# Extra PE warm-up matmuls in the opening slots of the main loop, written to a different PSUM bank

A Trainium2 kernel in raw Bass, reviewed for correctness before it was run.

## The reference

~~~python
import numpy as np
import jax
import jax.numpy as jnp
def _softmax(x, axis=-1):
    return jax.nn.softmax(x, axis=axis)
def _gelu(x):
    return jax.nn.gelu(x, approximate=True)
def _silu(x):
    return jax.nn.silu(x)
def _sigmoid(x):
    return jax.nn.sigmoid(x)
def _layernorm(x, axis=-1, eps=1e-05):
    m = jnp.mean(x, axis=axis, keepdims=True)
    v = jnp.var(x, axis=axis, keepdims=True)
    return (x - m) / jnp.sqrt(v + eps)
def _scatter_add(tgt, idx, src, axis=0):
    return tgt.at[idx].add(src)
def _segment_sum(src, seg, n):
    return jax.ops.segment_sum(src, seg, n)
kernel_name = 'mk_seq_preln_d1_jaxref_r4_fe9ed5'
def setup_inputs(seed: int=0):
    np.random.seed(seed)
    _w = jnp.asarray
    def _L0_attn_setup():
        import jax, jax.numpy as jnp
        import numpy as np
        MODEL_DIM = 256
        NUM_HEADS = 16
        HEAD_DIM = MODEL_DIM // NUM_HEADS
        WINDOW_SIZE = 64
        BATCH = 1
        SEQ_LEN = 1024
        def local_causal_bias(seq_len, window_size, dtype):
            i = jnp.arange(seq_len)[:, None]
            j = jnp.arange(seq_len)[None, :]
            allowed = (j <= i) & (j > i - window_size)
            neg_inf = jnp.array(-jnp.inf, dtype=dtype)
            return jnp.where(allowed, jnp.array(0.0, dtype=dtype), neg_inf)
        key = jax.random.key(seed)
        k_h, k_q, k_k, k_v, k_o = jax.random.split(key, 5)
        s = 1.0 / np.sqrt(MODEL_DIM)
        hidden = jax.random.normal(k_h, (BATCH, SEQ_LEN, MODEL_DIM), dtype=jnp.float32)
        Wq = jax.random.normal(k_q, (MODEL_DIM, MODEL_DIM), dtype=jnp.float32) * s
        Wk = jax.random.normal(k_k, (MODEL_DIM, MODEL_DIM), dtype=jnp.float32) * s
        Wv = jax.random.normal(k_v, (MODEL_DIM, MODEL_DIM), dtype=jnp.float32) * s
        Wo = jax.random.normal(k_o, (MODEL_DIM, MODEL_DIM), dtype=jnp.float32) * s
        return {'hidden': hidden, 'Wq': Wq, 'Wk': Wk, 'Wv': Wv, 'Wo': Wo}
    _L0_attn_in = _L0_attn_setup()
    def _L0_ffn_setup():
        import jax, jax.numpy as jnp
        import numpy as np
        EPS = 1e-05
        def _quantize(W):
            gamma = jnp.mean(jnp.abs(W))
            return jnp.clip(jnp.round(W / (gamma + EPS)), -1.0, 1.0)
        key = jax.random.key(seed)
        k_x, k_w1, k_b1, k_w2, k_b2 = jax.random.split(key, 5)
        n_embd = 256
        d_ff = 4 * n_embd
        B, S = (4, 1024)
        bound1 = 1.0 / np.sqrt(n_embd)
        bound2 = 1.0 / np.sqrt(d_ff)
        x = jax.random.normal(k_x, (B, S, n_embd), dtype=jnp.float32)
        W1 = jax.random.uniform(k_w1, (d_ff, n_embd), jnp.float32, -bound1, bound1)
        b1 = jax.random.uniform(k_b1, (d_ff,), jnp.float32, -bound1, bound1)
        W2 = jax.random.uniform(k_w2, (n_embd, d_ff), jnp.float32, -bound2, bound2)
        b2 = jax.random.uniform(k_b2, (n_embd,), jnp.float32, -bound2, bound2)
        return {'x': x, 'W1': W1, 'b1': b1, 'W2': W2, 'b2': b2}
    _L0_ffn_in = _L0_ffn_setup()
    _d = {'L0_attn_hidden': _L0_attn_in['hidden'], 'L0_attn_Wq': _L0_attn_in['Wq'], 'L0_attn_Wk': _L0_attn_in['Wk'], 'L0_attn_Wv': _L0_attn_in['Wv'], 'L0_attn_Wo': _L0_attn_in['Wo'], 'L0_ffn_W1': _L0_ffn_in['W1'], 'L0_ffn_b1': _L0_ffn_in['b1'], 'L0_ffn_W2': _L0_ffn_in['W2'], 'L0_ffn_b2': _L0_ffn_in['b2']}
    _x0 = _d['L0_attn_hidden']
    _d['L0_attn_hidden'] = jax.random.normal(jax.random.fold_in(jax.random.key(seed), 1), (4, 2048, 256), dtype=_x0.dtype)
    del _x0
    return _d
def reference(L0_attn_hidden, L0_attn_Wq, L0_attn_Wk, L0_attn_Wv, L0_attn_Wo, L0_ffn_W1, L0_ffn_b1, L0_ffn_W2, L0_ffn_b2):
    def _L0_attn_ref(hidden, Wq, Wk, Wv, Wo):
        import jax, jax.numpy as jnp
        import numpy as np
        MODEL_DIM = 256
        NUM_HEADS = 16
        HEAD_DIM = MODEL_DIM // NUM_HEADS
        WINDOW_SIZE = 64
        BATCH = 1
        SEQ_LEN = 1024
        def local_causal_bias(seq_len, window_size, dtype):
            i = jnp.arange(seq_len)[:, None]
            j = jnp.arange(seq_len)[None, :]
            allowed = (j <= i) & (j > i - window_size)
            neg_inf = jnp.array(-jnp.inf, dtype=dtype)
            return jnp.where(allowed, jnp.array(0.0, dtype=dtype), neg_inf)
        B, S, D = hidden.shape
        def proj(x, W):
            y = jnp.einsum('bsd,ed->bse', x, W)
            return y.reshape(B, S, NUM_HEADS, HEAD_DIM).transpose(0, 2, 1, 3)
        q = proj(hidden, Wq)
        k = proj(hidden, Wk)
        v = proj(hidden, Wv)
        scale = 1.0 / np.sqrt(HEAD_DIM)
        bias = local_causal_bias(S, WINDOW_SIZE, hidden.dtype)
        scores = jnp.einsum('bhqd,bhkd->bhqk', q, k) * scale + bias
        attn = jax.nn.softmax(scores, axis=-1)
        out = jnp.einsum('bhqk,bhkd->bhqd', attn, v)
        out = out.transpose(0, 2, 1, 3).reshape(B, S, D)
        return jnp.einsum('bsd,ed->bse', out, Wo)
    def _L0_ffn_ref(x, W1, b1, W2, b2):
        import jax, jax.numpy as jnp
        import numpy as np
        EPS = 1e-05
        def _quantize(W):
            gamma = jnp.mean(jnp.abs(W))
            return jnp.clip(jnp.round(W / (gamma + EPS)), -1.0, 1.0)
        Wq1 = _quantize(W1)
        Wq2 = _quantize(W2)
        h = jax.nn.relu(jnp.einsum('bsd,fd->bsf', x, Wq1) + b1)
        out = jnp.einsum('bsf,df->bsd', h, Wq2) + b2
        return out
    x = L0_attn_hidden
    x = x + _L0_attn_ref(_layernorm(x, axis=-1), L0_attn_Wq, L0_attn_Wk, L0_attn_Wv, L0_attn_Wo)
    x = x + _L0_ffn_ref(_layernorm(x, axis=-1), L0_ffn_W1, L0_ffn_b1, L0_ffn_W2, L0_ffn_b2)
    return x
_drawn_inputs = setup_inputs
def setup_inputs(seed=0):
    import zlib
    import numpy as np
    out = dict(_drawn_inputs(seed))
    spreads = {}
    factors = {'L0_ffn_b1': 22.137, 'L0_ffn_b2': 64.0}
    for name, (base, spread) in spreads.items():
        noise = np.random.default_rng([zlib.crc32(name.encode()), seed]).standard_normal(out[name].shape)
        drawn = base * np.exp(spread * noise) if base else spread * noise
        out[name] = jnp.asarray(drawn.astype(out[name].dtype))
    for name, factor in factors.items():
        out[name] = (out[name] * factor).astype(out[name].dtype)
    return out
~~~

## The kernel before

This version passed the check below.

Parts that the change does not touch are left out, as marked.

~~~python
import concourse.bass as bass
from concourse import mybir
from contextlib import ExitStack
TOK, D, F = 8192, 256, 1024
CH = 512
NCH = TOK // CH
PER_BATCH = 2048 // CH
NQ = NCH * 16
NEG = -1e30
BIG = 61440.0
NX = 6
PARTS = ((0, 0), (1, 0), (0, 1))
WS = 256.0
V_LATE = 10
A_T, A_Q, A_K, A_V = (1, 2), (5, 14), (6, 15), (10, 13)
A_STATS, A_RSTD, A_NORM = (-24, -14), -12, (-7, -6)
N_STATS, N_RSTD, N_NORM = ((-14, 1, 11), (-13, 2, 17)), (-12, 3, 21), ((-5, 7, 23), (-3, 9, 22))
Q_DMA, K_DMA, V_DMA, A_CARRY = (7, 20), (15, 22), 17, 1
C_WO, C_STATS, C_RSTD = (8, 11), (10, 14), (12, 16)
C_T, C_F, C_Y = (12, 17), (14, 20), (18, 25)
OUT_DMA, X_DMA = (23, 29), 36
X_LATE = (8, 17, 25)
PV_LAG, O_ADD, O_SPLIT = 8, 9, 15
R_INV, R_PARK, R_WIDEN, R_MUL = 9, 10, 11, 13
L_MAX, L_EXP, L_TURN, L_PART = 0, 1, 2, 3
NP = 3
V_CLEAR = (15, 18, 22, 26)
W_ABS, W_TERNARY, W_FOLD = (1, 2, 3, 4), (6, 8, 10, 12, 14, 16, 18, 20), (15, 16, 17, 18, 19, 20)
SLOTS = range(-44, NQ + 48)
def chunk_at(n, pos, first):
    c, r = divmod(n - pos, 16)
    c += first
    return c if r == 0 and 0 <= c < NCH else None
def stage_a(n, pos):
    return chunk_at(n, pos, 1)
def norm_at(n, pos, front):
    c = stage_a(n, pos)
    return 1 + front.index(n) if n in front else c if c == 0 or c and c > len(front) else None
def v_at(n, t):
    c = stage_a(n, A_V[t])
    return c if t else 1 if n == V_LATE else None if c == 1 else c
def spread(n, pos, soonest):
    c = stage_a(n, pos)
    return 0 if n == soonest - 16 else c or None
def stage_c(n, pos):
    return chunk_at(n, pos, -1)
def pair_at(n, lag):
    h, r = divmod(n - lag, 8)
    return divmod(h, 2) if r == 0 and 0 <= h < 2 * NCH else None
def group_at(n, lag):
    g, r = divmod(n - lag, 4)
    return g if r == 0 and 0 <= g < 4 * NCH else None
def values_at(n, lag):
    return 0 if n == lag + 2 else group_at(n, lag) or None
def _turns():
    pos = {("C", "wo0"): C_WO[0], ("C", "wo1"): C_WO[1]}
    for h in range(2):
        pos["C", f"t{h}"] = C_T[h]
        pos["C", f"y{h}"] = C_Y[h]
        for f in range(4):
            pos["C", f"f{h}{f}"] = C_F[h] + f
    for i, p in enumerate((A_T[0], A_T[1], A_Q[0], A_K[0], A_V[0], A_V[1], A_Q[1], A_K[1])):
        pos["A", i] = p
    order = [(V_LATE if (stage, c, name) == ("A", 1, 4) else 16 * (c + (1 if stage == "C" else -1)) + p, stage == "A", i, stage, c, name)
             for c in range(NCH) for i, ((stage, name), p) in enumerate(pos.items())]
    turn, holder, nxt = {}, {}, 0
    for slot, _, _, stage, c, name in sorted(order):
        nxt = nxt + 1 if slot >= W_FOLD[5] + 2 else (nxt + 1) % 2
        bank = 4 + nxt % 4
        if stage == "A" and c == 0 and 2 <= name < 6:
            bank = name - 2
        turn[stage, c, name] = bank, holder.get(bank)
        holder[bank] = stage, c, name
    names = [key[1:] for key in turn if key[0] == "C"]
    split = [key for key in names if key[1][0] in "tf"]
    return turn, {key: i for i, key in enumerate(names)}, {key: i for i, key in enumerate(split)}
TURN, USE, SPLIT = _turns()
def build(nc, x_d, wq_d, wk_d, wv_d, wo_d, w1_d, b1_d, w2_d, b2_d, identf_d, maskf_d, smask_d, kmask_d, out_d):
    f32, f16, b16 = mybir.dt.float32, mybir.dt.float16, mybir.dt.bfloat16
    ALU, ACT, AX = mybir.AluOpType, mybir.ActivationFunctionType, mybir.AxisListType
    x_t = x_d.rearrange("b s d -> (b s) d").rearrange("(c t p) d -> c p t d", p=128, t=4)
    out_t = out_d.rearrange("b s d -> (b s) d").rearrange("(c t p) d -> c p t d", p=128, t=4)
    with ExitStack() as ctx:
        def sb(name, shape, dt):
            return ctx.enter_context(nc.sbuf_tensor(name, shape, dt))
        def sem(name):
            return ctx.enter_context(nc.semaphore(name))
        identf = sb("identf", [128, 128], f32)
        identb = sb("identb", [128, 128], b16)
        maskf = sb("maskf", [128, 384], b16)
        mhalf = sb("mhalf", [128, 4], f32)
        onesf = sb("onesf", [128, 128], f32)
        ones = sb("ones", [128, 256], f16)
        wT = {n: [sb(f"w{n}{p}", [128, 2, 256], f16) for p in "hl"] for n in "qkvo"}
        w1T = sb("w1T", [128, 2, F], f16)
        w1L = sb("w1L", [128, F], f16)
        w2T = sb("w2T", [128, 8, D], f16)
        fold = [sb(f"fold{i}", [128, 128], f16) for i in range(4)]
        identh = sb("identh", [128, 128], f16)
        bp = sb("bp", [128, F + D], f16)
        xs = [sb(f"x{i}", [128, 4, D], f32) for i in range(NX)]
        xnA = sb("xnA", [128, 4, D], f32)
        xnC = sb("xnC", [128, 2, D], f32)
        xTA = [sb(f"xTA{p}", [128, 2, 512], f16) for p in "hl"]
        xTC = [sb(f"xTC{p}", [128, 2, 256], f16) for p in "hl"]
        stA = sb("stA", [128, 4, 6], f32)
        stC = sb("stC", [128, 2, 6], f32)
        mvA = sb("mvA", [128, 4, 3], f32)
        mvC = sb("mvC", [128, 2, 3], f32)
        veA = sb("veA", [128, 4], f32)
        veC = sb("veC", [128, 2], f32)
        meanA = sb("meanA", [128, 4], f32)
        meanC = sb("meanC", [128, 2], f32)
        shiftA = [sb(f"shiftA{i}", [128, 4], f32) for i in range(2)]
        shiftC = [sb(f"shiftC{i}", [128, 2], f32) for i in range(2)]
        rstdA = [sb(f"rstdA{i}", [128, 4], f32) for i in range(2)]
        rstdC = [sb(f"rstdC{i}", [128, 2], f32) for i in range(2)]
        qst = [sb(f"qs{t}", [128, 2, CH], f16) for t in range(2)]
        kst = [[sb(f"kst{b}{t}", [128, 2, 64 + CH], f16) for t in range(2)] for b in range(2)]
        qbd = [sb(f"qbd{t}", [128, 2, 4, 128, 4], f16) for t in range(2)]
        qm = sb("qm", [128, 2, 4, 128, 4], f16)
        ks = [sb(f"k{g}", [128, 1 + g // 2, 64 + CH], f16) for g in range(4)]
        kw = [sb(f"kw{g}", [128, 16, 96], f16) for g in range(2)]
        vd = sb("vd", [128, 4, 2, 4, 16, 4], f16)
        vb = [sb(f"vb{i}", [128, 4, 4, 2, 4, 16, 4], f16) for i in range(3)]
        pr = [sb(f"p{i}", [128, 384], f32) for i in range(NP)]
        pt = [sb(f"pt{i}", [128, 384], f32) for i in range(3)]
        negm = [sb(f"negm{i}", [128, 4], f32) for i in range(4)]
        rsum = [sb(f"rsum{t}", [128, 2, 4, 4], f32) for t in range(2)]
        rden = [sb(f"rden{t}", [128, 2, 32], f32) for t in range(2)]
        rturn = [sb(f"rturn{t}", [128, 2, 32], f32) for t in range(2)]
        rwide = [sb(f"rwide{t}", [128, CH], f32) for t in range(2)]
        th = [sb(f"th{i}", [128, 1600], f16) for i in range(2)]
        tl = [sb(f"tl{i}", [128, 1600], f16) for i in range(2)]
        osum = sb("osum", [128, 2, CH], f32)
        ohalf = sb("ohalf", [64, CH], f32)
        oT = [sb(f"oT{p}", [128, 2, CH], f16) for p in "hl"]
        hT = [sb(f"hT{p}", [128, 8, CH // 2], f16) for p in "hl"]
        gpart = sb("gpart", [128, 2, 2], f32)
        gsum = sb("gsum", [128, 2], f32)
        thr = sb("thr", [128, 2], f32)
        nthr = sb("nthr", [128, 2], f32)
        parked = [nc.dram_tensor(f"parked{t}", (2, 128, 32), f32, kind="Internal").ap() for t in range(2)]
        banks = [ctx.enter_context(nc.psum_tensor(f"ps{i}", [128, 512], f32)) for i in range(8)]
        sbank, pvbank, cbank = banks[0:3], banks[3], banks[6:8]
        d_x = [sem(f"d_x{i}") for i in range(NX)]
        d_xb, d_id, d_m, d_b = sem("d_xb"), sem("d_id"), sem("d_m"), sem("d_b")
        d_w = {n: sem(f"d_w{n}") for n in "qkvo12"}
        d_q = [sem(f"d_q{t}") for t in range(2)]
        d_k = [sem(f"d_k{g}") for g in range(4)]
        d_v = [sem(f"d_v{b}") for b in range(3)]
        d_out = [sem(f"d_out{i}") for i in range(2)]
        d_p, d_r = ([sem(f"{n}{t}") for t in range(2)] for n in ("d_p", "d_r"))
        s_sc, s_pv, s_a, s_c = sem("s_sc"), sem("s_pv"), sem("s_a"), sem("s_c")
        s_wp, s_tp, s_gt, s_fp = sem("s_wp"), sem("s_tp"), sem("s_gt"), sem("s_fp")
        s_mx, s_rd, s_rt, s_on, s_tr = sem("s_mx"), sem("s_rd"), sem("s_rt"), sem("s_on"), sem("s_tr")
        s_alo, s_cdv, s_osum = sem("s_alo"), sem("s_cdv"), sem("s_osum")
        s_stA, s_agA, s_mvA, s_xnA = sem("s_stA"), sem("s_agA"), sem("s_mvA"), sem("s_xnA")
        s_stC, s_agC, s_mvC, s_xnC = sem("s_stC"), sem("s_agC"), sem("s_mvC"), sem("s_xnC")
        s_const, s_wlo, s_fc = sem("s_const"), sem("s_wlo"), sem("s_fc")
        s_xn0 = sem("s_xn0")
        s_gs, s_thr, s_tb, s_td = sem("s_gs"), sem("s_thr"), sem("s_tb"), sem("s_td")
        s_fe = sem("s_fe")
        s_ex, s_ahi, s_chi = sem("s_ex"), sem("s_ahi"), sem("s_chi")
        s_oc, s_whi, s_abs, s_mask = sem("s_oc"), sem("s_whi"), sem("s_abs"), sem("s_mask")
        s_lo, s_powA, s_rsA, s_powC, s_rsC = (
            sem("s_lo"), sem("s_powA"), sem("s_rsA"), sem("s_powC"), sem("s_rsC"))
        s_car, s_oh, s_ol, s_hp = sem("s_car"), sem("s_oh"), sem("s_ol"), sem("s_hp")
        d_s, d_km, s_zk, s_zm, s_kw = sem("d_s"), sem("d_km"), sem("s_zk"), sem("s_zm"), sem("s_kw")
        s_bz, s_bh, s_bias, s_zq, s_zv = sem("s_bz"), sem("s_bh"), sem("s_bias"), sem("s_zq"), sem("s_zv")
        nat = {n: xs[2 + i // 2][:, 2 * (i % 2):2 * (i % 2) + 2, :] for i, n in enumerate("qkvo")}
        n1, n2 = (vb[2][:, 2 * i:2 * i + 2].rearrange("p m a b c d e -> p (m a b c d e)").bitcast(f32) for i in range(2))
        junk = [hT[i // 2][:, 4 * (i % 2):4 * (i % 2) + 4, :].rearrange("p a b -> p (a b)") for i in range(4)]
        n1, n2 = n1.rearrange("p (a b) -> p a b", b=256), n2.rearrange("p (a b) -> p a b", b=1024)
        smask, kmask = pr[0][:, 0:256].bitcast(f16), pr[0][:, 256:304].bitcast(f16)
        bt = (hT[0][:, :, :].rearrange("p a b -> p (a b)").bitcast(f32), hT[1][:, 0:2, :].rearrange("p a b -> p (a b)").bitcast(f32))
        below = hT[1][:, 4:8, :].rearrange("p a b -> p (a b)").bitcast(f32)
        def by_four(bank):
            return bank[:, :].rearrange("p (b q) -> p q b", b=4)
        def a_bank(c, w):
            return banks[TURN["A", c, w - 8 * c][0]]
        def c_bank(c, name):
            return banks[TURN["C", c, name][0]]
        def place_k(e, c, t, groups=(0, 1)):
            e.wait_ge(s_alo, 8 * c + 4 + 4 * t)
            if c >= 1:
                e.wait_ge(s_car, 2 * (c - 1) + t + 1)
            else:
                e.wait_ge(s_zk, 1)
                e.wait_ge(s_kw, 2)
            for g in (2 * t + i for i in groups):
                if c >= 1:
                    e.wait_ge(s_sc, 16 * (c - 1) + 4 * g + 4)
                w, src = 64 + CH, kst[c % 2][t][:, :, :].tensor
                row = 64 * (g % 2) * 2 * w
                if t:
                    e.dma_start(ks[g][:, :, :].rearrange("p m n -> p (m n)"),
                                bass.AP(tensor=src, offset=row, ap=[[2 * w, 64], [0, 2], [1, 2 * w]])).then_inc(d_k[g], 16)
                else:
                    e.dma_start(ks[g][:, 0, :], bass.AP(tensor=src, offset=row, ap=[[2 * w, 64], [0, 2], [1, w]])
                                ).then_inc(d_k[g], 16)
                    e.dma_start(bass.AP(tensor=kw[g][:, :, :].tensor, offset=0, ap=[[2 * 1536, 64], [1, 1536]]),
                                bass.AP(tensor=src, offset=row + w, ap=[[2 * w, 64], [32, 16], [1, 96]])).then_inc(d_k[g], 16)
        def place_q(e, c, t, heads=((0, 1, 2, 3), (0, 1, 2, 3), (0, 1, 2, 3))):
            if c >= 1:
                e.wait_ge(s_sc, 16 * (c - 1) + 8 * t + 8)
            else:
                e.wait_ge(s_zq, 1)
            for (to, v), hs in zip(((qbd[t], 0), (qm, 0), (qbd[t], 1)), heads):
                if to is qm and t == 1:
                    continue
                if to is qm and c == 0:
                    e.wait_ge(s_zm, 1)
                e.wait_ge((s_ahi, s_alo)[v], 8 * c + 3 + 4 * t)
                for h in hs:
                    e.dma_start(bass.AP(tensor=to[:, :, :, :, :].tensor, offset=(32 * h + v) * 4096 + 128 * h,
                                        ap=[[2 * 4096, 16], [512, 8], [1, 128]]),
                                qst[t][32 * h:32 * h + 32, v, :]).then_inc(d_q[t], 16)
        NQD, NKD = (12, 8), (2, 1)
        block = ctx.enter_context(nc.Block())
        @block.sync
        def _(e):
            def place_v(c, m):
                b = c % 3
                e.wait_ge(s_alo, 8 * c + 6)
                e.wait_ge(s_zv, min(c, 2) + 1)
                if c >= 3:
                    e.wait_ge(s_pv, 4 * (c - 1))
# ... lines 229 to 372 left out
        def _(e):
# ... lines 374 to 398 left out
            def weights(ws):
                for w in ws:
                    n, t = "qkvo"[w // 2], w % 2
                    e.wait_ge(s_wp, w + 1)
                    hi, src = wT[n][0][:, t, :], banks[4 + w % 4][:, 0:256]
                    if n == "v":
                        hi, src = hi.rearrange("p (a g) -> p g a", g=4), src.rearrange("p (g a) -> p g a", g=4)
# ... lines 406 to 413 left out
            def fold_w1(j):
                cols = slice(512 * (j % 2), 512 * (j % 2) + 512)
                dst = (w1T[:, 0, cols], w1L[:, cols], w1T[:, 1, cols])[j // 2]
                e.wait_ge(s_fp, j + 1)
                e.activation(dst, cbank[0][:, :], ACT.Copy).then_inc(s_fe, 1)
            def exps(n):
                p, m, bank = pr[n % NP], negm[n % 4], sbank[n % 3]
# ... lines 421 to 545 left out
        def _(e):
            def consts():
                e.memset(mhalf[:, :], -0.5).then_inc(s_const, 1)
                e.memset(mvA[:, :, 2:3], 1e-5)
                e.memset(onesf[:, :], 1.0)
                e.memset(ones[:, :], 1.0).then_inc(s_const, 1)
                e.memset(mvC[:, :, 2:3], 1e-5)
                for t in range(2):
# ... lines 554 to 566 left out
            def weights(ws):
                for w in ws:
                    n, t, bank = "qkvo"[w // 2], w % 2, banks[4 + w % 4]
                    hi, lo, src = wT[n][0][:, t, :], wT[n][1][:, t, :], bank[:, 0:256]
                    if n == "v":
# ... lines 572 to 583 left out
            def thresholds():
                e.wait_ge(s_gt, 1)
                e.tensor_scalar(thr[:, :], cbank[0][:, 0:2], 1.0 / (D * F), 1e-5, ALU.mult, ALU.add).then_inc(s_thr, 1)
                e.wait_ge(s_thr, 1)
                e.tensor_scalar(nthr[:, :], thr[:, :], -0.5, None, ALU.mult).then_inc(s_thr, 1)
# ... lines 589 to 591 left out
            def ternary(j):
                bank, k = cbank[(j + 1) % 2 if j < 4 else 1], j // 4
                if j < 4:
                    dst = w1T[:, j // 2, (j % 2) * 512:(j % 2) * 512 + 512]
# ... lines 596 to 604 left out
            def biggest(n):
# ... lines 606 to 608 left out
                e.tensor_reduce(negm[n % 4][:, :], sbank[n % 3][:, 0:384].rearrange("p (a b) -> p a b", b=96),
                                AX.X, ALU.max, negate=True).then_inc(s_mx, 1)
            def inverse(c, t):
                e.wait_ge(s_ex, 16 * c + 8 * t + 8)
# ... lines 613 to 635 left out
            def a_aggr(c):
# ... lines 637 to 642 left out
                e.wait_ge(s_agA, c + 1)
                e.tensor_reduce(meanA[:, :], mvA[:, :, 0:1], AX.X, ALU.max, negate=True)
                e.tensor_reduce(veA[:, :], mvA[:, :, 1:3], AX.X, ALU.add).then_inc(s_mvA, 1)
            def a_t(c, k):
# ... lines 647 to 680 left out
            def c_stats(c, u):
# ... lines 682 to 691 left out
                e.wait_ge(s_agC, h + 1)
                e.tensor_reduce(meanC[:, :], mvC[:, :, 0:1], AX.X, ALU.max, negate=True)
                e.tensor_reduce(veC[:, :], mvC[:, :, 1:3], AX.X, ALU.add).then_inc(s_mvC, 1)
            def c_t(c, h):
# ... lines 696 to 757 left out
                    if c is not None:
                        a_v(c, t)
                if n == A_NORM[0] - 16:
                    first_norm()
                for u in range(2):
                    c = norm_at(n, A_STATS[u], N_STATS[u])
                    if c is not None:
                        a_stats(c, u)
                        if u:
                            a_aggr(c)
                    c = stage_c(n, C_STATS[u])
                    if c is not None:
                        c_stats(c, u)
        @block.tensor
        def _(e):
            def weights(ws):
                for w in ws:
                    n, t, bank = "qkvo"[w // 2], w % 2, banks[4 + w % 4]
                    e.wait_ge(d_w[n], 32 if n == "q" else 16)
                    if w >= 4:
                        e.wait_ge(s_wlo, w - 3)
                    for c in range(2):
                        ins = e.transpose(bank[:, c * 128:(c + 1) * 128], nat[n][:, c, t * 128:(t + 1) * 128],
                                          identf[:, :])
                    ins.then_inc(s_wp, 1)
            def mean():
                e.wait_ge(s_gs, 1)
                e.matmul(cbank[0][:, 0:2], onesf[:, 0:128], gsum[:, :], start=True, stop=True).then_inc(s_gt, 1)
            def ternary(j):
                bank = cbank[(j + 1) % 2 if j < 4 else 1]
                if j == 0:
                    e.wait_ge(d_w["1"], 16)
                    e.wait_ge(d_w["2"], 16)
                if j == 1:
                    e.wait_ge(s_thr, 1)
                if j >= 2:
                    e.wait_ge(s_td, j - 1 if j < 4 else j)
                for k in range(4):
                    if j < 4:
                        src = n1[:, 4 * (j % 2) + k, (j // 2) * 128:(j // 2) * 128 + 128]
                    else:
                        f = 2 * (j - 4) + k // 2
                        src = n2[:, k % 2, f * 128:f * 128 + 128]
                    ins = e.transpose(bank[:, k * 128:(k + 1) * 128], src, identf[:, :])
                ins.then_inc(s_tp, 1)
            def fold_w1(j):
                bank, cols = cbank[0], slice(512 * (j % 2), 512 * (j % 2) + 512)
                if j == 0:
                    e.wait_ge(s_fc, 2)
                    e.wait_ge(s_bias, 1)
                if j == 0:
                    e.wait_ge(s_td, 4)
                else:
                    e.wait_ge(s_fe, j)
                if j < 2:
                    e.matmul(bank[:, :], identh[:, :], w1T[:, 0, cols], start=True, stop=False)
                    ins = e.matmul(bank[:, :], fold[0][:, :], w1T[:, 1, cols], start=False, stop=True)
                else:
                    e.matmul(bank[:, :], fold[1][:, :], w1T[:, 1, cols], start=True, stop=False)
                    ins = e.matmul(bank[:, :], fold[2 if j >= 4 else 3][:, :], bp[:, cols], start=False, stop=True)
                ins.then_inc(s_fp, 1)
            def scores(n):
                c, g, iq = n // 16, n // 4 % 4, n % 4
                bank = sbank[n % 3]
                first = c % PER_BATCH == 0 and iq == 0
                if n >= 3:
                    e.wait_ge(s_ex, n - 2)
                else:
                    e.wait_ge(s_mask, 1)
                    e.wait_ge(s_alo, n + 3)
                e.wait_ge(d_q[g // 2], 16 * NQD[g // 2] * (c + 1))
                e.wait_ge(d_k[g], 16 * NKD[g // 2] * (c + 1))
                if first:
                    e.matmul(bank[:, 0:384], identb[:, :], maskf[:, :], start=True, stop=False, skip_group_check=True)
                elif g >= 2:
                    ends = bank[:, 0:384].rearrange("p (u j k) -> p u j k", j=3, k=32)[:, :, 0:3:2, :]
                    seen = maskf[:, 288:384].rearrange("p (j k) -> p j k", k=32)[:, 0:3:2, :]
                    e.matmul(ends, identb[:, :], seen.unsqueeze(1).to_broadcast([128, 4, 2, 32]), start=True, stop=False,
                             skip_group_check=True)
                for u in range(4):
                    blk = 4 * iq + u
                    for m in range(2):
                        to = qm if g < 2 and m else qbd[g // 2]
                        keys = kw[g][:, blk, :] if g < 2 and m else ks[g][:, m, 32 * blk:32 * blk + 96]
                        ins = e.matmul(bank[:, 96 * u:96 * u + 96], to[:, g % 2, blk % 4, :, blk // 4], keys,
                                       start=(g < 2 and not first and m == 0 and u == 0),
                                       stop=(m == 1 and u == 3), skip_group_check=True)
                ins.then_inc(s_sc, 1)
            def values(gg):
                c, g = gg // 4, gg % 4
                e.wait_ge(s_lo, 4 * gg + 4)
                e.wait_ge(d_v[c % 3], 256 * (c // 3 + 1))
                if gg >= 1:
                    e.wait_ge(s_osum, gg)
                else:
                    e.wait_ge(s_alo, 6)
                k0 = 0 if c % PER_BATCH == 0 else -2
                for k in range(k0, 16):
                    i0, i1 = max(k, 0), min(k + 3, 16)
                    off, num = 64 * i0 + 32 * k + 64, i1 - i0
                    lhs = vb[(c if k >= 0 else c - 1) % 3][:, k % 4, k % 16 // 4, :, :, :, g].rearrange("p v h d -> p (v h d)")
                    for tt in (th, tl):
                        rhs = tt[gg % 2][:, off:off + 64 * num].rearrange("p (a b) -> p a b", b=64)[:, :, 0:32]
                        ins = e.matmul(pvbank[:, 32 * i0:32 * i1], lhs, rhs, start=(k == k0 and tt is th),
                                       stop=(k == 15), skip_group_check=True)
                ins.then_inc(s_pv, 1)
            def free(stage, c, name):
                bank, held = TURN[stage, c, name]
                if held is None and bank < 4:
                    return banks[bank]
                if held is None and bank < 6:
                    e.wait_ge(s_wlo, 6)
                elif held is None:
                    e.wait_ge(s_fe, 6)
                    e.wait_ge(s_td, 8)
                elif held[0] == "A":
                    e.wait_ge(s_alo, 8 * held[1] + held[2] + 1)
                else:
                    e.wait_ge(s_cdv, USE[held[1:]] + 1)
                return banks[bank]
            def a_t(c, k):
                bank = free("A", c, k)
                for t in range(4):
                    if t % 2 == 0:
                        e.wait_ge(s_xnA, 2 * c + 1 + t // 2)
                        if c == 0 and t == 2:
                            e.wait_ge(s_xn0, 1)
                    ins = e.transpose(bank[:, 128 * t:128 * t + 128], xnA[:, t, k * 128:(k + 1) * 128], identf[:, :])
                ins.then_inc(s_a, 1)
            def a_qk(c, t, n):
                bank = free("A", c, (2, 6)[t] + "qk".index(n))
                e.wait_ge(s_ahi, 8 * c + 2)
                m = 0
                for wp, xp in PARTS:
                    if xp:
                        e.wait_ge(s_alo, 8 * c + 2)
                    for k in range(2):
                        ins = e.matmul(bank[:, :], wT[n][wp][:, k, 128 * t:128 * t + 128], xTA[xp][:, k, :],
                                       start=(m == 0), stop=(m == 5))
                        m += 1
                ins.then_inc(s_a, 1)
            def a_v(c, u):
                bank = free("A", c, 4 + u)
                for t in range(2):
                    m = 0
                    for wp, xp in PARTS:
                        for k in range(2):
                            ins = e.matmul(bank[:, t * 256:(t + 1) * 256],
                                           xTA[xp][:, k, (2 * u + t) * 128:(2 * u + t + 1) * 128],
                                           wT["v"][wp][:, k, :], start=(m == 0), stop=(m == 5))
                            m += 1
                ins.then_inc(s_a, 1)
            def wo(c, u):
                bank = free("C", c, f"wo{u}")
                e.wait_ge(s_td, 8)
                e.wait_ge(s_ol, 2 * c + 2)
                for t in range(2):
                    m = 0
                    for wp, xp in PARTS:
                        for k in range(2):
                            ins = e.matmul(bank[:, t * 256:(t + 1) * 256],
                                           oT[xp][:, k, (2 * u + t) * 128:(2 * u + t + 1) * 128],
                                           wT["o"][wp][:, k, :], start=(m == 0), stop=(m == 5))
                            m += 1
                ins.then_inc(s_c, 1)
            def c_t(c, h):
                e.wait_ge(s_xnC, 2 * c + h + 1)
                bank = free("C", c, f"t{h}")
                for k in range(2):
                    for t in range(2):
                        at = (k * 2 + t) * 128
                        ins = e.transpose(bank[:, at:at + 128], xnC[:, t, k * 128:(k + 1) * 128], identf[:, :])
                ins.then_inc(s_c, 1)
            def c_f(c, h, f):
                bank = free("C", c, f"f{h}{f}")
                if c == 0:
                    e.wait_ge(s_fe, 6)
                e.wait_ge(s_chi, SPLIT[c, f"t{h}"] + 1)
                for j in range(2):
                    ff, o = slice((2 * f + j) * 128, (2 * f + j + 1) * 128), slice(j * 256, j * 256 + 256)
                    for xp in range(2):
                        if xp:
                            e.wait_ge(s_cdv, USE[c, f"t{h}"] + 1)
                        for k in range(2):
                            w = w1L[:, ff] if xp and k else w1T[:, k, ff]
                            ins = e.matmul(bank[:, o], w, xTC[xp][:, k, :], start=(xp + k == 0),
                                           stop=(xp + k == 2))
                ins.then_inc(s_c, 1)
            def c_y(c, h, t):
                bank = free("C", c, f"y{h}")
                o = slice(t * 256, (t + 1) * 256)
                e.matmul(bank[:, o], ones[:, 0:128], bp[:, F:], start=True, stop=False)
                for hp, done, count in ((0, s_chi, SPLIT), (1, s_cdv, USE)):
                    for f in range(8):
                        if f % 2 == 0:
                            e.wait_ge(done, count[c, f"f{h}{f // 2}"] + 1)
                        ins = e.matmul(bank[:, o], hT[hp][:, f, t * 128:(t + 1) * 128], w2T[:, f, :],
                                       start=False, stop=(f == 7 and hp == 1))
                if t:
                    ins.then_inc(s_c, 1)
            def idle(count):
                for _ in range(count):
                    e.matmul(banks[3][:, 0:256], ones[:, 0:128], ones[:, :], start=True, stop=True)
            e.wait_ge(s_const, 2)
            idle(28)
            e.wait_ge(d_id, 16)
            for n in SLOTS:
                if n == -16:
                    weights(range(4))
                    idle(8)
                    weights(range(4, 6))
                    idle(6)
                if n == -13:
                    weights(range(6, 8))
                if n == W_TERNARY[0] - 1:
                    mean()
                if n in W_TERNARY:
                    ternary(W_TERNARY.index(n))
                for j in range(6):
                    if n == W_FOLD[j]:
                        fold_w1(j)
                if 0 <= n < NQ:
                    scores(n)
                gg = values_at(n, PV_LAG)
                if gg is not None:
                    values(gg)
                for h in range(2):
                    c = stage_c(n, C_WO[h])
                    if c is not None:
                        wo(c, h)
                    c = stage_c(n, C_T[h])
                    if c is not None:
                        c_t(c, h)
                    for f in range(4):
                        c = stage_c(n, C_F[h] + f)
                        if c is not None:
                            c_f(c, h, f)
                    for t in range(2):
                        c = stage_c(n, C_Y[h] + t)
                        if c is not None:
                            c_y(c, h, t)
                for t in range(2):
                    c = stage_a(n, A_T[t])
                    if c is not None:
                        a_t(c, t)
                    c = stage_a(n, A_Q[t])
                    if c is not None:
                        a_qk(c, t, "q")
                    c = stage_a(n, A_K[t])
                    if c is not None:
                        a_qk(c, t, "k")
                    c = v_at(n, t)
                    if c is not None:
                        a_v(c, t)
_INS = ["L0_attn_hidden", "L0_attn_Wq", "L0_attn_Wk", "L0_attn_Wv", "L0_attn_Wo",
        "L0_ffn_W1", "L0_ffn_b1", "L0_ffn_W2", "L0_ffn_b2"]
def _constants():
    import numpy as np
    q = np.arange(128)[:, None, None] % 32
    u = np.arange(4)[None, :, None]
    k = np.arange(96)[None, None, :]
    seen = (k <= q + 64) & (k > q) & (u >= 0)
    inside = 32 * u - 64 + k >= 0
    maskf = np.where(seen & inside, 0.0, NEG).astype(np.float32).reshape(128, 384)
    smask, kmask = np.zeros((128, 128), np.float16), np.zeros((128, 96), np.float16)
    q = np.arange(128) % 32
    for r in range(32):
        smask[2 * r + 1], kmask[2 * r + 1, r] = BIG * (q >= r), -BIG
    for r in range(1, 32):
        smask[2 * (31 + r) + 1], kmask[2 * (31 + r) + 1, 64 + r] = BIG * (q < r), -BIG
    smask = np.repeat(smask, 4, axis=1)
    return {"identf": np.eye(128, dtype=np.float32), "maskf": maskf, "smask": smask, "kmask": kmask}
def kernel(**inputs):
    import numpy as np
    import concourse.bacc as bacc
    from concourse.bass_utils import run_bass_kernel_spmd
    nc = bacc.Bacc("TRN2", target_bir_lowering=False, num_devices=1, dynamic_dma_scratch_size=1024)
    arrays, args = {}, []
    for name, a in [(n, inputs[n]) for n in _INS] + list(_constants().items()):
        a = np.ascontiguousarray(a)
        arrays[f"in_{name}"] = a
        args.append(nc.dram_tensor(f"in_{name}", a.shape, mybir.dt.from_np(a.dtype), kind="ExternalInput").ap())
    out = nc.dram_tensor("out", (4, 2048, 256), mybir.dt.float32, kind="ExternalOutput").ap()
    build(nc, *args, out)
    r = run_bass_kernel_spmd(nc, [arrays], core_ids=[0])
    return r.results[0]["out"]
~~~

## The change

The change keeps the TensorEngine busy through the opening slots, where it would otherwise wait for the first scores' operands and the FFN weight statistics, so that its clock does not fall back to the slow rate. `WARM` gives the number of dummy matmuls for slots 0, 2, 3, 4 and 5. `idle` gains a bank argument, and the new calls write `cbank[1]`, because `banks[3]` then holds chunk 0 values and later the PV accumulation. The results are never read, and `ternary(0)` overwrites the bank from slot 6.

~~~diff
--- before.py
+++ after.py
@@ -24,8 +24,9 @@
 R_INV, R_PARK, R_WIDEN, R_MUL = 9, 10, 11, 13
 L_MAX, L_EXP, L_TURN, L_PART = 0, 1, 2, 3
 NP = 3
 V_CLEAR = (15, 18, 22, 26)
+WARM = {0: 20, 2: 5, 3: 8, 4: 10, 5: 12}
 W_ABS, W_TERNARY, W_FOLD = (1, 2, 3, 4), (6, 8, 10, 12, 14, 16, 18, 20), (15, 16, 17, 18, 19, 20)
 SLOTS = range(-44, NQ + 48)
 def chunk_at(n, pos, first):
     c, r = divmod(n - pos, 16)
@@ -954,11 +955,11 @@
                         ins = e.matmul(bank[:, o], hT[hp][:, f, t * 128:(t + 1) * 128], w2T[:, f, :],
                                        start=False, stop=(f == 7 and hp == 1))
                 if t:
                     ins.then_inc(s_c, 1)
-            def idle(count):
+            def idle(count, bank=banks[3]):
                 for _ in range(count):
-                    e.matmul(banks[3][:, 0:256], ones[:, 0:128], ones[:, :], start=True, stop=True)
+                    e.matmul(bank[:, 0:256], ones[:, 0:128], ones[:, :], start=True, stop=True)
             e.wait_ge(s_const, 2)
             idle(28)
             e.wait_ge(d_id, 16)
             for n in SLOTS:
@@ -968,8 +969,9 @@
                     weights(range(4, 6))
                     idle(6)
                 if n == -13:
                     weights(range(6, 8))
+                idle(WARM.get(n, 0), cbank[1])
                 if n == W_TERNARY[0] - 1:
                     mean()
                 if n in W_TERNARY:
                     ternary(W_TERNARY.index(n))
~~~

## The check

The check is the build for the chip, then a run in the instruction-level simulator with its race detector on. The run must end, and the outputs must be finite and agree with the reference within bounds. The ways it can end:

A. it passes
B. a data race: two accesses to the same memory (SBUF, PSUM or DRAM) that nothing orders, a PSUM bank conflict among them
C. a semaphore race: a wait that different increments can meet, or an increment or clear that is not ordered with a wait and can change what the wait sees
D. deadlock or hang: instructions wait on each other for ever, whether the build finds the cycle, the simulator stops, or the run times out
E. NaN or inf turns up in an output or on the way
F. wrong values: finite, but they differ from the reference by more than the check allows
G. a read of memory that was never written or still holds another tile's data, or an access out of bounds
H. the build refuses the kernel: no space, an operand or instruction that the hardware rules do not allow, or a check of the builder such as low-precision accumulation
I. the chip stops the program with an error

## The review, before the run

The change adds PE writes and no waits. The only memory written is `cbank[1]`, which is `banks[7]`, columns 0 to 255. The question is who touched bank 7 last before slot 0 and whether PE has waited for that access.

**Users of bank 7 up to slot 6**
- `weights` uses `banks[4 + w % 4]`, so w=3 and w=7 transpose into bank 7.
- w=7 is issued at slot -13. ScalarE reads `src` for the high half, and VectorE then reads `bank[:, 0:256]` for the low half.
- `_turns` alternates only banks 4 and 5 before slot 22 (`(nxt + 1) % 2`). Chunk 0 names 2 to 5 go to banks 0 to 3. No stage A output is in bank 7.
- `mean` and `thresholds` use `cbank[0]`. `ternary(0)` takes `cbank[1]` at slot 6, after the last warm-up at slot 5.

The one dangerous pair is therefore the evacuation of w=7 against `idle(20, cbank[1])` at slot 0.

**What PE has waited for by then**
- `weights(range(6, 8))` waits `s_wlo >= w - 3`, at most 4. That covers w=3, the earlier occupant.
- `free` for chunk 0 names 0 and 1 waits `s_wlo >= 6`. No PE line waits for 8.
- `a_qk(0, ...)` waits `s_ahi >= 2` and `s_alo >= 2`. `free` for names 6 and 7 waits `s_alo` 1 and 2.
- `a_v(0, ...)` uses fresh banks 2 and 3 and waits for nothing.
- The `s_xnA` and `s_xn0` waits belong to `a_t` at slots -15 and -14, before the w=7 transposes are issued.

`e.wait_ge(s_alo, n + 3)` is inside `scores(0)`, which comes after `idle` in the same slot. The largest VectorE counts known to PE at the new write are thus `s_wlo` 6 and `s_alo` 2. The evacuation of w=7 is `s_wlo` 8.

The write is safe only if VectorE's program handles w=7 before the low half of `a_t(0, 1)`, the increment that makes `s_alo` 2. VectorE's slot loop is left out. PE issues w=6 and w=7 after both `a_t` transposes, the `o` weights are not needed until slot 24, and the low half of `xTA` gates the first projections. The natural VectorE order is `s_alo` 1 and 2, then `s_wlo` 7 and 8, then `s_alo` 3. In that order nothing orders the ACT and DVE reads before the dummy write.

The old code did not need this edge. Before `ternary(0)`, PE had waited `s_alo` 7 and 8 in `free` for chunk 1 at slots 1 and 2, and `s_gs` in `mean`. Slots 2 to 5 may be covered by the same `s_alo` waits. Slot 0 is not.

The Trainium skill's PSUM page says that different engines on one bank and quadrant collide without arbitration. The footprints here are identical: all partitions, columns 0 to 255. Simulated time may well separate them, but a race detector needs an ordering edge.

**Checked and safe**
- Operands: `ones` is written before `s_const` reaches 2, which PE waits for before its first idle.
- Shape: `[128, 256]` fp32 fits one bank, and fp16 operands match the old idle calls.
- Accumulation: each dummy has `start=True, stop=True`, and no group is open in bank 7.
- Leftover values: `ternary(0)` writes all 512 columns before VectorE reads them on `s_tp`.
- Semaphores: `idle` increments and waits on none, so no count moves and no cycle appears.
- Old calls: the default `banks[3]` keeps them unchanged, and they all precede `a_v(0, 1)`.
- Python: `WARM.get(n, 0)` gives an empty loop elsewhere, and `cbank` is defined before the block.

The place that deserves least trust is slot 0, with no `s_wlo >= 8` before it. What could save it is a hidden VectorE order that evacuates w=7 early.

Chances: A 34%, B 60%, C 1%, D 1%, E 0.5%, F 2%, G 0.5%, H 0.5%, I 0.5%.

Forecast: B

## The result

The version failed with a data race.

~~~text
PsumBankConflict: PSUM bank conflict (core 0): PE WRITE(ps7) and the earlier Activation READ(ps7) both use PSUM bank 7, partitions 0-31, and nothing orders them: the earlier instruction is Activation instruction #20 and engine PE is only synchronized with Activation instructions through #18. Two engines may not access one 2048-byte PSUM bank within the same 32-partition quadrant at the same time, reads included and whether or not their bytes overlap (here partitions 0-127 on Activation and 0-127 on PE): the bank is one single-ported RAM per partition and the hardware does not arbitrate. On trn2 the NEFF runs to completion and NRT reports TRAINIUM_NC_ERROR_TYPE_PSUM_COLLISION (NRT_EXEC_COMPLETED_WITH_ERR, code 1004), a colliding read can return corrupted data and a colliding Activation or DVE write is mostly dropped; measured for every pairing of a PE write, an Activation read or write and a DVE read or write in one block, clean across quadrants and across banks. Order the two with a semaphore wait, or put them on different banks. (neuron-cc's scheduler fences such pairs, in a pass concourse does not run; Tile serializes the accesses to each PSUM bank.)
Prior Instruction I-3227 : ACT Activation wait:S[s_wp]>=8 out=[dt.float16@woh_set+256:[[512, 128], [1, 256]]] in=[dt.float32@ps7_set:[[512, 128], [1, 256]], 0, 256, 0] func=ActivationFunctionType.Copy  update:S[s_whi]++1
Current Instruction I-9653 :  PE Matmult out=[dt.float32@ps7_set:[[512, 128], [1, 256]]] in=[dt.float16@ones_set:[[256, 128], [1, 256]], dt.float16@ones_set:[[256, 128], [1, 128]]] start_tensor_calc=True stop_tensor_calc=True tile_size=(128, 128) tile_position=(0, 0) 
~~~

## The repair

A later version passed the same check. Against the failing version:

~~~diff
--- before.py
+++ after.py
@@ -964,18 +964,20 @@
             e.wait_ge(d_id, 16)
             for n in SLOTS:
                 if n == -16:
                     weights(range(4))
                     idle(8)
                     weights(range(4, 6))
                     idle(6)
                 if n == -13:
                     weights(range(6, 8))
+                if n == 0:
+                    e.wait_ge(s_wlo, 8)
                 idle(WARM.get(n, 0), cbank[1])
                 if n == W_TERNARY[0] - 1:
                     mean()
                 if n in W_TERNARY:
                     ternary(W_TERNARY.index(n))
                 for j in range(6):
                     if n == W_FOLD[j]:
                         fold_w1(j)
                 if 0 <= n < NQ:
~~~

## Why

**The lines.** The fault is the new call `idle(WARM.get(n, 0), cbank[1])`. It makes PE write `banks[7]` with no wait for that bank's last readers placed before it. `WARM` is first non-zero at slot 0, so the 20 dummy matmuls of slot 0 are the first new writes to bank 7. The older `idle` calls keep the default `banks[3]`.

**The earlier occupant.** `weights` transposes into `banks[4 + w % 4]`, so w=7 lands in `banks[7]`, columns 0 to 255. PE issues it at slot -13 in `weights(range(6, 8))`. ScalarE then copies the high half out, and VectorE takes the low half from `bank[:, 0:256]`.

The tool's prior instruction is that copy. It waits `S[s_wp]>=8`, reads `ps7`, writes `woh_set+256` and increments `s_whi`. Index w=7 gives `"qkvo"[3]`, which is `o`, and t=1, which is the second 256-column half of `woh`. The current instruction is a matmul of `ones` by `ones` into 256 columns of `ps7`, which only the new `idle` calls issue.

**What PE had waited for.** Besides `s_const`, `s_xnA`, `s_xn0` and the DMA waits on `d_id` and `d_w`, the waits PE has executed before the dummies of slot 0 are these:
- `weights` waits `s_wlo` up to 4, at w=7.
- `free` waits `s_wlo` 6 for chunk 0, names 0 and 1. It waits `s_alo` 1 and 2 for names 6 and 7.
- `a_qk` waits `s_ahi` 2 and `s_alo` 2 for chunk 0.

None of these names the w=7 evacuation. The tool puts that evacuation at Activation instruction #20 and says PE is synchronized only through #18. This fits `s_ahi` 2 being the last ScalarE work PE knew of, with the w=6 and w=7 copies after it. The ScalarE slot order is left out, so the identity of #18 and #19 is inferred.

The wait `s_alo >= n + 3` in `scores(0)` comes later in the same slot, too late to help. Before the change, the next PE write to bank 7 was `ternary(0)` at slot 6. By then PE had passed `s_alo` 7 and 8 in `free` for chunk 1 at slots 1 and 2, and `s_gs` in `mean`. That version passed the check.

**The repair.** `if n == 0: e.wait_ge(s_wlo, 8)` stands just before the `idle` call and is the whole repair. There are eight weight pieces, and PE's own wait `e.wait_ge(s_wlo, w - 3)` counts one `s_wlo` per piece in order, so the eighth belongs to w=7 and VectorE's read of bank 7 is finished when the wait passes. The low half is what remains after the high half. The VectorE evacuation therefore presumably waits for ScalarE's `s_whi`, which carries the order back to the ScalarE read. Those VectorE lines are left out, but the passing run shows that the checker found the chain complete.

One wait is enough, because the warm-ups at slots 2 to 5 follow it in PE program order. It is a real ordering edge and so cures the fault rather than silencing the check. The repair leaves the `WARM` counts, the `bank` parameter and the matmul operands unchanged.

**Not settled.** The message says that nothing orders the two accesses. It does not say that they overlapped in simulated time. No run shown tells whether the warm-up or the added wait changes the kernel's duration.

## On a chip

It could do harm: if a dummy matmul met the ScalarE or VectorE read of bank 7, the Trainium skill's PSUM page says the run ends with status 1004 and colliding reads mostly return wrong data. A dummy that landed before the read would also replace the transposed `Wo` piece, as the code shows. Whether the two would meet in time on a chip is not shown.

## The review in hindsight

The review named the right letter, slot, bank and pair of accesses. The deciding step was to list the PE waits before slot 0 and set the highest counts against the one needed: "The largest VectorE counts known to PE at the new write are thus `s_wlo` 6 and `s_alo` 2. The evacuation of w=7 is `s_wlo` 8." It also saw that `scores(0)` waits only after the dummies of the same slot, and named waits PE had passed before `ternary(0)` at slot 6.

One small flaw: the order argument was worked out for VectorE only, with its "natural VectorE order". The tool reported the ScalarE read, which the review named but did not argue separately. The same argument on that engine needed one more line, that PE's last direct wait on what appears to be a ScalarE count was `s_ahi` 2 and that nothing on PE waits for `s_whi`. The missing edge named, "no `s_wlo >= 8` before it", is exactly what the repair adds.

## What to carry to other kernels

When a dummy or warm-up matmul is pointed at another PSUM bank, find the last instruction on every engine that touched that bank, and check that PE has waited for its completion before the new write. A result that nobody reads is still a write. A bank whose next use was safe at a later slot may owe that safety to waits between the two slots, so moving the first write earlier may need its own wait.
